# Embedding gather, three feature-interaction layers and a dense scoring tower

A Trainium2 kernel in raw Bass, and a series of changes to it. Each change is traced through the code, then its result is given.

The batch of 512 runs as four blocks of 128 samples, each with four macros of 32, sixteen tiles of eight and 40 slots per macro; the `body` of the PE, the scalar and the vector engine issues its share of each slot, and the pool engine's goes tile by tile. The pool engine gathers the next block's embeddings and adds scaled products, while the PE fills the four-bank ring `p_u` with ten quads per tile, of which the scalar engine scales the even ones and the vector engine chains the odd ones. Between quads the engines prepare the next macro through `p_sel`, `z0` and `p_x1`. `layer2` and `keep_g` fill `g_all`, and in macro 0 of the following block, or after the loop for the last block, the tower turns it into outputs through the single bank `p_z`. Counting semaphores order every hand-over, and each wait stands in its engine's program at the slot where the work is issued.

## The inputs

The reference program's inputs, by name, type and shape:

~~~text
dense_ctx: float32 [512, 16]
ids: int32 [512, 39]
tbl_0: float32 [12500, 16]
tbl_1: float32 [1000, 16]
tbl_2: float32 [125000, 16]
tbl_3: float32 [1000, 16]
tbl_4: float32 [125000, 16]
tbl_5: float32 [12500, 16]
tbl_6: float32 [1000, 16]
tbl_7: float32 [125000, 16]
tbl_8: float32 [12500, 16]
tbl_9: float32 [1000, 16]
tbl_10: float32 [12500, 16]
tbl_11: float32 [125000, 16]
tbl_12: float32 [125000, 16]
tbl_13: float32 [125000, 16]
tbl_14: float32 [1250, 16]
tbl_15: float32 [1000, 16]
tbl_16: float32 [125000, 16]
tbl_17: float32 [1000, 16]
tbl_18: float32 [1250, 16]
tbl_19: float32 [12500, 16]
tbl_20: float32 [125000, 16]
tbl_21: float32 [12500, 16]
tbl_22: float32 [125000, 16]
tbl_23: float32 [125000, 16]
tbl_24: float32 [1000, 16]
tbl_25: float32 [1000, 16]
tbl_26: float32 [125000, 16]
tbl_27: float32 [1000, 16]
tbl_28: float32 [1250, 16]
tbl_29: float32 [125000, 16]
tbl_30: float32 [12500, 16]
tbl_31: float32 [125000, 16]
tbl_32: float32 [12500, 16]
tbl_33: float32 [12500, 16]
tbl_34: float32 [12500, 16]
tbl_35: float32 [125000, 16]
tbl_36: float32 [12500, 16]
tbl_37: float32 [12500, 16]
tbl_38: float32 [1000, 16]
W_top1: float32 [400, 512]
b_top1: float32 [512]
W_top2: float32 [512, 256]
b_top2: float32 [256]
W_top3: float32 [256, 1]
L0_rec_W0: float32 [128, 1521]
L0_rec_b0: float32 [128]
L0_rec_W1: float32 [128, 4992]
L0_rec_b1: float32 [128]
L0_rec_W2: float32 [128, 4992]
L0_rec_b2: float32 [128]
~~~

## The kernel

This version passes the check below.

~~~python
import concourse.bass as bass
from concourse import mybir
from contextlib import ExitStack
FP32 = mybir.dt.float32
FP32R = mybir.dt.float32r
BF16 = mybir.dt.bfloat16
INT32 = mybir.dt.int32
ALU = mybir.AluOpType
ACT = mybir.ActivationFunctionType
AX = mybir.AxisListType
B, F, D, H, CTX = 512, 39, 16, 128, 16
TOP1, TOP2 = 512, 256
BLOCK_B, MACRO_B, TILE_B = 128, 32, 8
BLOCKS = B // BLOCK_B
MACROS = BLOCK_B // MACRO_B
TILES = MACRO_B // TILE_B
COLS = MACRO_B * D
SHIFTS = (F + 1) // 2
STACK = 3
ROWS = STACK * F
GROUPS = -(-SHIFTS // STACK)
GROUP_ROWS = [F * min(STACK, SHIFTS - STACK * k) for k in range(GROUPS)]
QUADS = 10
S_COLUMNS, S_FACTOR = 3, 5
S_PAIR = [7 + 3 * k for k in range(GROUPS)]
S_ADD = [s + 5 for s in S_PAIR]
S_SPLIT, S_TRANSPOSE = 27, (31, 35)
Q_LAYER2 = 3
S_Z3, S_Z3_STEP, S_H1, S_H2, S_Y = 16, 5, 26, 30, 34
QUAD_J = [list(range(36, 39))] + [list(range(4 * q, 4 * q + 4)) for q in range(9)]
SLOTS = TILES * QUADS
RING = 4
GJ = F + 1
C1 = TOP1 // 128
C2 = TOP2 // 128
W1_PARTS = 3
U_BLOCK = MACROS * SLOTS
TILES_BLOCK = MACROS * TILES
GATHER_BLOCK = 16 * F
CHAIN_TILE = 20
A_TILE = 5
GATHER_TILES = 10
SUM_TILE = 4
def need(engine, sem, value):
    if isinstance(value, int) and value <= 0:
        return
    engine.wait_ge(sem, value)
def build(nc, tables, ids, consts_bf, mask_d, w0_d, w1_d, w2_d, b1_d, cols_d, wt1_d, wt2_d, ctx_d, out):
    with ExitStack() as ctx:
        def sb(name, shape, dt=FP32):
            return ctx.enter_context(nc.sbuf_tensor(name, shape, dt))
        def bank(name):
            return ctx.enter_context(nc.psum_tensor(name, [128, 512], FP32))
        def sem(name):
            return ctx.enter_context(nc.semaphore(name))
        idx = sb("idx", [128, F], INT32)
        emb = sb("emb", [128, F * D])
        rest = sb("rest", [128, D, F])
        parts = sb("parts", [128, D, ROWS], BF16)
        x0s = sb("x0s", [ROWS, BLOCK_B, D], BF16)
        consts = sb("consts", [128, 128 + (GROUPS + 1) * ROWS + F], BF16)
        ident = consts[:, 0:128]
        sel_a_w = consts[0:ROWS, 128:128 + ROWS]
        sel_b_w = [consts[0:ROWS, 128 + (k + 1) * ROWS:128 + (k + 1) * ROWS + GROUP_ROWS[k]]
                   for k in range(GROUPS)]
        sel_i = consts[0:ROWS, 128 + (GROUPS + 1) * ROWS:128 + (GROUPS + 1) * ROWS + F]
        mask = sb("mask", [128, TILE_B])
        w0ab = sb("w0ab", [ROWS, 2, GROUPS, H])
        w0 = sb("w0", [ROWS, GROUPS, H])
        w1h = sb("w1h", [H, F * H], FP32R)
        w1l = sb("w1l", [H, F * H], FP32R)
        w2 = sb("w2", [H, F, H])
        g_all = sb("g_all", [H, GJ, BLOCK_B])
        w1_raw = g_all[:, 0:F, :].rearrange("k j h -> k (j h)")
        b1 = sb("b1", [128, H])
        cols = sb("cols", [128, C1 + 2 * C2 + 2])
        b2d = sb("b2d", [128, 1])
        wt1 = sb("wt1", [128, 3, TOP1])
        wt1c = sb("wt1c", [CTX, TOP1])
        wt2 = sb("wt2", [128, C1, TOP2])
        ctxt = sb("ctxt", [CTX, B])
        fac_a = sb("fac_a", [ROWS, COLS])
        z0 = sb("z0", [ROWS, 2, COLS])
        x1f = sb("x1f", [H, COLS])
        x1h = sb("x1h", [H, 2, COLS], FP32R)
        x1l = sb("x1l", [H, 2, COLS], FP32R)
        x0t = sb("x0t", [128, 2, TILES, GJ])
        bd = sb("bd", [128, TILES, TILE_B, GJ])
        start = sb("start", [128, 2, 3, H])
        prod = sb("prod", [128, 2, 4, 4 * H])
        psum_a = sb("psum_a", [128, 2, 4 * H])
        chain = sb("chain", [128, 2, 4, H])
        total = sb("total", [128, 2, 4 * H])
        half = sb("half", [128, 2 * H])
        x2t = sb("x2t", [128, 2, H])
        z1 = sb("z1", [H, B])
        z2 = sb("z2", [H, BLOCK_B])
        z3 = sb("z3", [H, BLOCK_B])
        h1 = sb("h1", [128, C1, BLOCK_B])
        h2 = sb("h2", [128, C2, BLOCK_B])
        y = sb("y", [1, B])
        bt1 = [cols[:, c:c + 1] for c in range(C1)]
        bt2 = [cols[:, C1 + c:C1 + c + 1] for c in range(C2)]
        wt3 = [cols[:, C1 + C2 + c:C1 + C2 + c + 1] for c in range(C2)]
        b0 = cols[:, C1 + 2 * C2:C1 + 2 * C2 + 1]
        b2 = cols[:, C1 + 2 * C2 + 1:C1 + 2 * C2 + 2]
        p_u = [bank(f"p_u{i}") for i in range(RING)]
        p_sel = bank("p_sel")
        p_x1 = bank("p_x1")
        p_g = bank("p_g")
        p_z = bank("p_z")
        p_tr = p_z[0:ROWS, :].bitcast(BF16)
        idx_in = sem("idx_in")
        consts_in = sem("consts_in")
        mask_in = sem("mask_in")
        w0_in = sem("w0_in")
        w1_in = [sem(f"w1_in{i}") for i in range(W1_PARTS)]
        w2_in = sem("w2_in")
        b1_in = sem("b1_in")
        cols_in = sem("cols_in")
        tower_in = sem("tower_in")
        gathered = sem("gathered")
        ones_set = sem("ones_set")
        w0_summed = sem("w0_summed")
        w1h_made = sem("w1h_made")
        w1l_made = sem("w1l_made")
        b2d_made = sem("b2d_made")
        split_step = sem("split_step")
        tr_full = sem("tr_full")
        x0s_made = sem("x0s_made")
        xt_full = sem("xt_full")
        x0t_made = sem("x0t_made")
        a_full = sem("a_full")
        a_made = sem("a_made")
        b_full = sem("b_full")
        z0_made = sem("z0_made")
        l0_added = sem("l0_added")
        x1f_made = sem("x1f_made")
        x1h_made = sem("x1h_made")
        x1l_made = sem("x1l_made")
        z1_made = sem("z1_made")
        bd_made = sem("bd_made")
        u_full = sem("u_full")
        a_scaled = sem("a_scaled")
        chained = sem("chained")
        summed = sem("summed")
        halved = sem("halved")
        x2_made = sem("x2_made")
        g_full = sem("g_full")
        g_kept = sem("g_kept")
        z3_full = sem("z3_full")
        z3_made = sem("z3_made")
        h1_full = sem("h1_full")
        h1_made = sem("h1_made")
        h2_full = sem("h2_full")
        h2_made = sem("h2_made")
        y_full = sem("y_full")
        y_made = sem("y_made")
        stored = sem("stored")
        block = ctx.enter_context(nc.Block())
        def over_blocks(engine, body):
            body(0, False, True)
            with engine.Fori(1, BLOCKS - 1) as n:
                body(n, True, True)
            body(BLOCKS - 1, True, False)
        @block.sync
        def _(sp):
            sp.dma_start(idx[:], ids[0]).then_inc(idx_in, 16)
            sp.dma_start(consts[:], consts_bf).then_inc(consts_in, 16)
            step = F * H // W1_PARTS
            for i in range(W1_PARTS):
                sp.dma_start(w1_raw[:, i * step:(i + 1) * step], w1_d[:, i * step:(i + 1) * step]).then_inc(w1_in[i], 16)
            sp.dma_start(w0ab[:].rearrange("p a k h -> p (a k h)"), w0_d).then_inc(w0_in, 16)
            sp.dma_start(cols[:], cols_d).then_inc(cols_in, 16)
            sp.dma_start(mask[:], mask_d).then_inc(mask_in, 16)
            sp.dma_start(b1[:], b1_d).then_inc(b1_in, 16)
            sp.dma_start(w2[:].rearrange("k j h -> k (j h)"), w2_d).then_inc(w2_in, 16)
            sp.dma_start(wt1[:], wt1_d[0:3 * 128, :].rearrange("(c p) n -> p c n", p=128)).then_inc(tower_in, 16)
            sp.dma_start(wt1c[:], wt1_d[3 * 128:3 * 128 + CTX, :]).then_inc(tower_in, 16)
            sp.dma_start(wt2[:], wt2_d.rearrange("(c p) n -> p c n", p=128)).then_inc(tower_in, 16)
            sp.dma_start(ctxt[:], ctx_d).then_inc(tower_in, 16)
            with sp.Fori(1, BLOCKS) as n:
                sp.wait_ge(gathered, n * GATHER_BLOCK)
                sp.dma_start(idx[:], ids[n]).then_inc(idx_in, 16)
            sp.wait_ge(y_made, BLOCKS)
            sp.dma_start(out.rearrange("b a -> a b"), y[:]).then_inc(stored, 16)
            sp.wait_ge(stored, 16)
        @block.gpsimd
        def _(pool):
            def gather(f):
                nc.gpsimd.indirect_dma_start(
                    out=emb[:, f * D:(f + 1) * D], out_offset=None, in_=tables[f],
                    in_offset=bass.IndirectOffsetOnAxis(ap=idx[:, 0 + f:f + 1], axis=0)).then_inc(gathered, 16)
            def body(n, has_prev, has_next):
                sent = 0
                for tt in range(TILES_BLOCK):
                    T = n * TILES_BLOCK + tt
                    p = tt % 2
                    if has_next and tt == 0:
                        pool.wait_ge(idx_in, 16 * n + 32)
                        pool.wait_ge(split_step, 4 * n + 4)
                    pool.wait_ge(a_scaled, A_TILE * T + 3)
                    need(pool, summed, SUM_TILE * (T - 1))
                    nc.gpsimd.tensor_tensor(out=psum_a[:, p, :], in0=prod[:, p, 0, :], in1=prod[:, p, 1, :],
                                            op=ALU.add).then_inc(summed, 1)
                    if has_next:
                        upto = min(F, -(-F * (tt + 1) // GATHER_TILES))
                        while sent < upto:
                            gather(sent)
                            sent += 1
                    for i in (2, 3):
                        pool.wait_ge(a_scaled, A_TILE * T + 2 + i)
                        pool.wait_ge(summed, SUM_TILE * T + i - 1)
                        nc.gpsimd.tensor_tensor(out=psum_a[:, p, :], in0=psum_a[:, p, :], in1=prod[:, p, i, :],
                                                op=ALU.add).then_inc(summed, 1)
                    pool.wait_ge(summed, SUM_TILE * T + 3)
                    pool.wait_ge(chained, CHAIN_TILE * (T + 1))
                    need(pool, halved, T - 1)
                    nc.gpsimd.tensor_tensor(out=total[:, p, :], in0=psum_a[:, p, :],
                                            in1=chain[:, p].rearrange("p a h -> p (a h)"),
                                            op=ALU.add).then_inc(summed, 1)
            pool.wait_ge(idx_in, 16)
            for f in range(F):
                gather(f)
            over_blocks(pool, body)
        @block.scalar
        def _(act):
            def evac_tr(n, r):
                need(act, b_full, MACROS * GROUPS * n)
                need(act, xt_full, MACROS * n)
                act.wait_ge(tr_full, 2 * n + r + 1)
                nc.scalar.activation(x0s[:, :, 8 * r:8 * r + 8],
                                     p_tr.rearrange("p (d b) -> p b d", d=8), ACT.Copy).then_inc(x0s_made, 1)
            def evac_x0t(M, par):
                act.wait_ge(xt_full, M + 1)
                need(act, chained, CHAIN_TILE * TILES * (M - 1))
                need(act, a_scaled, A_TILE * TILES * (M - 1))
                need(act, bd_made, TILES * (M - 1))
                nc.scalar.activation(x0t[:, par, :, 0:F],
                                     p_sel[:, 0:TILES * GJ].rearrange("p (t j) -> p t j", j=GJ)[:, :, 0:F],
                                     ACT.Copy).then_inc(x0t_made, 1)
            def evac_a(M):
                act.wait_ge(a_full, M + 1)
                need(act, z0_made, GROUPS * M)
                nc.scalar.activation(fac_a[:], p_sel[0:ROWS, :], ACT.Copy).then_inc(a_made, 1)
            def evac_x1(M, par):
                act.wait_ge(l0_added, GROUPS * (M + 1))
                need(act, z1_made, M)
                need(act, x1l_made, M)
                need(act, x1h_made, M)
                nc.scalar.activation(x1f[:], p_x1[:], ACT.Identity, bias=b0).then_inc(x1f_made, 1)
            def make_x1h(M, par):
                act.wait_ge(x1f_made, M + 1)
                need(act, u_full, SLOTS * (M - 1))
                nc.scalar.activation(x1h[:, par, :], x1f[:], ACT.Copy).then_inc(x1h_made, 1)
            def keep_g(T, tt):
                act.wait_ge(g_full, T + 1)
                nc.scalar.activation(g_all[:, :, TILE_B * tt:TILE_B * (tt + 1)],
                                     p_g[:, 0:TILE_B * GJ].rearrange("h (b j) -> h j b", j=GJ),
                                     ACT.Copy).then_inc(g_kept, 1)
            def scale_quad(T, tt, q):
                p, par, t = tt % 2, (tt // TILES) % 2, tt % TILES
                act.wait_ge(u_full, QUADS * T + q + 1)
                if q == 0:
                    need(act, chained, CHAIN_TILE * (T - 2) + 4)
                    dst = start[:, p].rearrange("p a h -> p (a h)")
                else:
                    need(act, summed, SUM_TILE * (T - 2) + 3)
                    dst = prod[:, p, q // 2 - 1, :]
                u = p_u[(QUADS * tt + q) % RING]
                for i, j in enumerate(QUAD_J[q]):
                    last = nc.scalar.activation(dst[:, i * H:(i + 1) * H], u[:, i * H:(i + 1) * H], ACT.Copy,
                                                scale=x0t[:, par, t, j:j + 1])
                last.then_inc(a_scaled, 1)
            def tower_z(n):
                act.wait_ge(z3_full, n + 1)
                need(act, h1_full, n)
                nc.scalar.activation(z3[:], p_z[:, 0:BLOCK_B], ACT.Identity, bias=b2d[:]).then_inc(z3_made, 1)
                act.wait_ge(g_kept, TILES_BLOCK * (n + 1))
                nc.scalar.activation(z2[:], g_all[:, F, :], ACT.Copy).then_inc(z3_made, 1)
            def tower_h1(n):
                act.wait_ge(h1_full, n + 1)
                need(act, h2_full, n)
                for c in range(C1):
                    nc.scalar.activation(h1[:, c, :], p_z[:, c * BLOCK_B:(c + 1) * BLOCK_B], ACT.Relu,
                                         bias=bt1[c]).then_inc(h1_made, 1)
            def tower_h2(n):
                act.wait_ge(h2_full, n + 1)
                need(act, y_full, n)
                for c in range(C2):
                    nc.scalar.activation(h2[:, c, :], p_z[:, c * BLOCK_B:(c + 1) * BLOCK_B], ACT.Relu,
                                         bias=bt2[c]).then_inc(h2_made, 1)
            def tower_y(n):
                act.wait_ge(y_full, n + 1)
                nc.scalar.activation(y[0:1, bass.ds(BLOCK_B * n, BLOCK_B)], p_z[0:1, 0:BLOCK_B],
                                     ACT.Copy).then_inc(y_made, 1)
            def body(n, has_prev, has_next):
                for m in range(MACROS):
                    M = n * MACROS + m
                    prepares = has_next or m < MACROS - 1
                    act.wait_ge(x0t_made, M + 1)
                    for s in range(SLOTS):
                        tt = m * TILES + s // QUADS
                        q = s % QUADS
                        T = n * TILES_BLOCK + tt
                        if q % 2 == 0:
                            scale_quad(T, tt, q)
                        if has_next and m == MACROS - 2 and s - 1 in S_TRANSPOSE:
                            evac_tr(n + 1, S_TRANSPOSE.index(s - 1))
                        if prepares and s == S_COLUMNS + 1:
                            evac_x0t(M + 1, (m + 1) % 2)
                        if prepares and s == S_FACTOR + 1:
                            evac_a(M + 1)
                        if prepares and s == S_ADD[-1] + 1:
                            evac_x1(M + 1, (m + 1) % 2)
                            make_x1h(M + 1, (m + 1) % 2)
                        if q == Q_LAYER2 + 1 and (has_prev or tt > 1):
                            if tt == 2:
                                need(act, z3_made, 2 * n)
                            keep_g(T - 2, (tt - 2) % TILES_BLOCK)
                        if has_prev and m == 0:
                            if s == S_Z3 + 7:
                                tower_z(n - 1)
                            if s == S_H1 + 1:
                                tower_h1(n - 1)
                            if s == S_H2 + 1:
                                tower_h2(n - 1)
                            if s == S_Y + 1:
                                tower_y(n - 1)
            step = F * H // W1_PARTS
            for i in range(W1_PARTS):
                act.wait_ge(w1_in[i], 16)
                nc.scalar.activation(w1h[:, i * step:(i + 1) * step], w1_raw[:, i * step:(i + 1) * step],
                                     ACT.Copy).then_inc(w1h_made, 1)
            act.wait_ge(cols_in, 16)
            nc.scalar.mul(b2d[:], b2, float(D)).then_inc(b2d_made, 1)
            act.wait_ge(b2d_made, 1)
            act.wait_ge(ones_set, 1)
            evac_tr(0, 0)
            evac_tr(0, 1)
            evac_x0t(0, 0)
            evac_a(0)
            evac_x1(0, 0)
            make_x1h(0, 0)
            act.wait_ge(w1l_made, W1_PARTS)
            over_blocks(act, body)
            n = BLOCKS - 1
            for tt in (TILES_BLOCK - 2, TILES_BLOCK - 1):
                keep_g(TILES_BLOCK * n + tt, tt)
            tower_z(n)
            tower_h1(n)
            tower_h2(n)
            tower_y(n)
        @block.vector
        def _(dve):
            def split_block(n):
                rows = emb[:].rearrange("p (j d) -> p d j", d=D)
                dve.wait_ge(gathered, GATHER_BLOCK * (n + 1))
                need(dve, tr_full, 2 * n)
                nc.vector.tensor_copy(parts[:, :, 0:F], rows).then_inc(split_step, 1)
                dve.wait_ge(split_step, 4 * n + 1)
                nc.vector.tensor_tensor(out=rest[:], in0=rows, in1=parts[:, :, 0:F],
                                        op=ALU.subtract).then_inc(split_step, 1)
                dve.wait_ge(split_step, 4 * n + 2)
                nc.vector.tensor_copy(parts[:, :, F:2 * F], rest[:]).then_inc(split_step, 1)
                dve.wait_ge(split_step, 4 * n + 3)
                nc.vector.tensor_tensor(out=parts[:, :, 2 * F:3 * F], in0=rest[:], in1=parts[:, :, F:2 * F],
                                        op=ALU.subtract).then_inc(split_step, 1)
            def product(M, k):
                rows = GROUP_ROWS[k]
                dve.wait_ge(a_made, M + 1)
                dve.wait_ge(b_full, GROUPS * M + k + 1)
                need(dve, l0_added, GROUPS * M + max(k - 1, 0))
                nc.vector.tensor_tensor(out=z0[0:rows, k % 2, :], in0=p_sel[0:rows, :], in1=fac_a[0:rows, :],
                                        op=ALU.mult).then_inc(z0_made, 1)
            def make_x1l(M, par):
                dve.wait_ge(x1h_made, M + 1)
                need(dve, u_full, SLOTS * (M - 1))
                nc.vector.tensor_tensor(out=x1l[:, par, :], in0=x1f[:], in1=x1h[:, par, :].bitcast(FP32),
                                        op=ALU.subtract).then_inc(x1l_made, 1)
                nc.vector.tensor_reduce(out=z1[:, bass.ds(M * MACRO_B, MACRO_B)],
                                        in_=x1f[:].rearrange("h (b d) -> h b d", d=D),
                                        op=ALU.add, axis=AX.X).then_inc(z1_made, 1)
            def make_bd(T, tt):
                par, t = (tt // TILES) % 2, tt % TILES
                need(dve, g_full, T - 3)
                nc.vector.tensor_tensor(
                    out=bd[:, t], in0=x0t[:, par, t].unsqueeze(1).to_broadcast([128, TILE_B, GJ]),
                    in1=mask[:].unsqueeze(2).to_broadcast([128, TILE_B, GJ]), op=ALU.mult).then_inc(bd_made, 1)
            def chain_quad(T, tt, q):
                p, par, t = tt % 2, (tt // TILES) % 2, tt % TILES
                k = q // 2
                dve.wait_ge(u_full, QUADS * T + q + 1)
                if k == 0:
                    dve.wait_ge(a_scaled, A_TILE * T + 1)
                    need(dve, summed, SUM_TILE * (T - 1))
                u = p_u[(QUADS * tt + q) % RING]
                for i, j in enumerate(QUAD_J[q]):
                    if k == 0:
                        add = b1[:] if i == 0 else start[:, p, i - 1, :]
                    else:
                        add = chain[:, p, i, :]
                        dve.wait_ge(chained, CHAIN_TILE * T + 4 * (k - 1) + i + 1)
                    nc.vector.scalar_tensor_tensor(
                        out=chain[:, p, i, :], in0=u[:, i * H:(i + 1) * H], scalar=x0t[:, par, t, j:j + 1],
                        in1=add, op0=ALU.mult, op1=ALU.add).then_inc(chained, 1)
            def fold_half(T, p):
                dve.wait_ge(summed, SUM_TILE * (T + 1))
                need(dve, x2_made, T)
                nc.vector.tensor_tensor(out=half[:], in0=total[:, p, 0:2 * H], in1=total[:, p, 2 * H:4 * H],
                                        op=ALU.add).then_inc(halved, 1)
            def fold_x2(T, p):
                dve.wait_ge(halved, T + 1)
                need(dve, g_full, T - 1)
                nc.vector.tensor_tensor(out=x2t[:, p, :], in0=half[:, 0:H], in1=half[:, H:2 * H],
                                        op=ALU.add).then_inc(x2_made, 1)
            def body(n, has_prev, has_next):
                for m in range(MACROS):
                    M = n * MACROS + m
                    prepares = has_next or m < MACROS - 1
                    dve.wait_ge(x0t_made, M + 1)
                    for s in range(SLOTS):
                        tt = m * TILES + s // QUADS
                        q = s % QUADS
                        T = n * TILES_BLOCK + tt
                        if q % 2 == 1:
                            chain_quad(T, tt, q)
                        if q == 9:
                            make_bd(T, tt)
                        if q == 5 and (has_prev or tt > 0):
                            fold_half(T - 1, (tt + 1) % 2)
                        if q == 7 and (has_prev or tt > 0):
                            fold_x2(T - 1, (tt + 1) % 2)
                        if has_next and m == MACROS - 2 and s == S_SPLIT:
                            split_block(n + 1)
                        for k in range(GROUPS):
                            if prepares and s == S_PAIR[k] + 1:
                                product(M + 1, k)
                        if prepares and s == S_ADD[-1] + 2:
                            make_x1l(M + 1, (m + 1) % 2)
            nc.vector.memset(x0t[:], 1.0).then_inc(ones_set, 1)
            dve.wait_ge(w0_in, 16)
            nc.vector.tensor_tensor(out=w0[:], in0=w0ab[:, 0], in1=w0ab[:, 1], op=ALU.add).then_inc(w0_summed, 1)
            step = F * H // W1_PARTS
            for i in range(W1_PARTS):
                dve.wait_ge(w1h_made, i + 1)
                nc.vector.tensor_tensor(out=w1l[:, i * step:(i + 1) * step], in0=w1_raw[:, i * step:(i + 1) * step],
                                        in1=w1h[:, i * step:(i + 1) * step].bitcast(FP32),
                                        op=ALU.subtract).then_inc(w1l_made, 1)
            dve.wait_ge(mask_in, 16)
            dve.wait_ge(b1_in, 16)
            split_block(0)
            for k in range(GROUPS):
                product(0, k)
            make_x1l(0, 0)
            over_blocks(dve, body)
            T = TILES_BLOCK * BLOCKS - 1
            fold_half(T, T % 2)
            fold_x2(T, T % 2)
        @block.tensor
        def _(pe):
            def transposes(n, r):
                pe.wait_ge(split_step, 4 * n + 4)
                need(pe, x0s_made, 2 * n + r)
                need(pe, y_made, n - 1)
                for d in range(8):
                    last = nc.tensor.transpose(p_tr[:, 128 * d:128 * (d + 1)], parts[:, 8 * r + d, :], ident)
                last.then_inc(tr_full, 1)
            def columns_on_partitions(n, m, M):
                pe.wait_ge(x0s_made, 2 * n + 2)
                need(pe, z0_made, GROUPS * M)
                for t in range(TILES):
                    b = m * MACRO_B + t * TILE_B
                    last = nc.tensor.matmul(p_sel[:, t * GJ:t * GJ + F],
                                            x0s[:, b:b + TILE_B, :].rearrange("p b d -> p (b d)"), sel_i,
                                            start=True, stop=True)
                last.then_inc(xt_full, 1)
            def x0_cols(m):
                return x0s[:, m * MACRO_B:(m + 1) * MACRO_B, :].rearrange("p b d -> p (b d)")
            def select_a(M, m):
                pe.wait_ge(x0t_made, M + 1)
                nc.tensor.matmul(p_sel[0:ROWS, :], sel_a_w, x0_cols(m), start=True, stop=True).then_inc(a_full, 1)
            def select_b(M, m, k):
                if k == 0:
                    pe.wait_ge(a_made, M + 1)
                else:
                    pe.wait_ge(z0_made, GROUPS * M + k)
                nc.tensor.matmul(p_sel[0:GROUP_ROWS[k], :], sel_b_w[k], x0_cols(m),
                                 start=True, stop=True).then_inc(b_full, 1)
            def add_group(M, k):
                pe.wait_ge(z0_made, GROUPS * M + k + 1)
                if k == 0:
                    need(pe, x1f_made, M)
                nc.tensor.matmul(p_x1[:], w0[0:GROUP_ROWS[k], k, :], z0[0:GROUP_ROWS[k], k % 2, :],
                                 start=(k == 0), stop=(k == GROUPS - 1)).then_inc(l0_added, 1)
            def quad(T, tt, q):
                par, t = (tt // TILES) % 2, tt % TILES
                if q % 2 == 0:
                    need(pe, a_scaled, A_TILE * T + q // 2 - 1)
                else:
                    need(pe, chained, CHAIN_TILE * T + 4 * (q // 2 - 1))
                js = QUAD_J[q]
                u = p_u[(QUADS * tt + q) % RING][:, 0:len(js) * H]
                xh = x1h[:, par, t * 128:(t + 1) * 128]
                xl = x1l[:, par, t * 128:(t + 1) * 128]
                wh = w1h[:, js[0] * H:(js[-1] + 1) * H]
                wl = w1l[:, js[0] * H:(js[-1] + 1) * H]
                nc.tensor.matmul(u, xh, wh, start=True, stop=False)
                nc.tensor.matmul(u, xh, wl, start=False, stop=False)
                nc.tensor.matmul(u, xl, wh, start=False, stop=True).then_inc(u_full, 1)
            def layer2(T, tt):
                t, p = tt % TILES, tt % 2
                pe.wait_ge(x2_made, T + 1)
                pe.wait_ge(bd_made, T + 1)
                need(pe, g_kept, T)
                nc.tensor.matmul(p_g[:, 0:TILE_B * GJ], x2t[:, p, :], bd[:, t].rearrange("p b j -> p (b j)"),
                                 start=True, stop=True).then_inc(g_full, 1)
            def tower_z3(n, j0, j1):
                if j0 == 0:
                    pe.wait_ge(g_kept, TILES_BLOCK * (n + 1))
                    pe.wait_ge(w2_in, 16)
                for j in range(j0, j1):
                    last = nc.tensor.matmul(p_z[:, 0:BLOCK_B], w2[:, j, :], g_all[:, j, :],
                                            start=(j == 0), stop=(j == F - 1))
                if j1 == F:
                    last.then_inc(z3_full, 1)
            def tower_1(n):
                pe.wait_ge(z3_made, 2 * (n + 1))
                pe.wait_ge(tower_in, 64)
                pe.wait_ge(z1_made, MACROS * (n + 1))
                for c in range(C1):
                    o = p_z[:, c * BLOCK_B:(c + 1) * BLOCK_B]
                    w = slice(c * 128, (c + 1) * 128)
                    nc.tensor.matmul(o, wt1[:, 0, w], z1[:, bass.ds(BLOCK_B * n, BLOCK_B)], start=True, stop=False)
                    nc.tensor.matmul(o, wt1[:, 1, w], z2[:], start=False, stop=False)
                    nc.tensor.matmul(o, wt1[:, 2, w], z3[:], start=False, stop=False)
                    last = nc.tensor.matmul(o, wt1c[:, w], ctxt[:, bass.ds(BLOCK_B * n, BLOCK_B)],
                                            start=False, stop=True)
                last.then_inc(h1_full, 1)
            def tower_2(n):
                pe.wait_ge(h1_made, C1 * (n + 1))
                for c in range(C2):
                    for i in range(C1):
                        last = nc.tensor.matmul(p_z[:, c * BLOCK_B:(c + 1) * BLOCK_B], wt2[:, i, c * 128:(c + 1) * 128],
                                                h1[:, i, :], start=(i == 0), stop=(i == C1 - 1))
                last.then_inc(h2_full, 1)
            def tower_3(n):
                pe.wait_ge(h2_made, C2 * (n + 1))
                for i in range(C2):
                    last = nc.tensor.matmul(p_z[0:1, 0:BLOCK_B], wt3[i], h2[:, i, :], start=(i == 0), stop=(i == C2 - 1))
                last.then_inc(y_full, 1)
            def prepare(n, m, M, s):
                if s == S_COLUMNS:
                    columns_on_partitions(n, m, M)
                if s == S_FACTOR:
                    select_a(M, m)
                for k in range(GROUPS):
                    if s == S_ADD[k]:
                        add_group(M, k)
                    if s == S_PAIR[k]:
                        select_b(M, m, k)
            def body(n, has_prev, has_next):
                for m in range(MACROS):
                    M = n * MACROS + m
                    pe.wait_ge(x1h_made, M + 1)
                    pe.wait_ge(x1l_made, M + 1)
                    for s in range(SLOTS):
                        tt = m * TILES + s // QUADS
                        q = s % QUADS
                        T = n * TILES_BLOCK + tt
                        if m < MACROS - 1:
                            prepare(n, m + 1, M + 1, s)
                        elif has_next:
                            prepare(n + 1, 0, M + 1, s)
                        if has_next and m == MACROS - 2 and s in S_TRANSPOSE:
                            transposes(n + 1, S_TRANSPOSE.index(s))
                        if q == Q_LAYER2 and (has_prev or tt > 1):
                            layer2(T - 2, (tt - 2) % TILES_BLOCK)
                        if has_prev and m == 0:
                            if S_Z3 <= s < S_Z3 + 8:
                                tower_z3(n - 1, S_Z3_STEP * (s - S_Z3), min(F, S_Z3_STEP * (s - S_Z3 + 1)))
                            if s == S_H1:
                                tower_1(n - 1)
                            if s == S_H2:
                                tower_2(n - 1)
                            if s == S_Y:
                                tower_3(n - 1)
                        quad(T, tt, q)
            pe.wait_ge(consts_in, 16)
            pe.wait_ge(w0_summed, 1)
            transposes(0, 0)
            transposes(0, 1)
            columns_on_partitions(0, 0, 0)
            select_a(0, 0)
            for k in range(GROUPS):
                select_b(0, 0, k)
                add_group(0, k)
            pe.wait_ge(w1l_made, W1_PARTS)
            over_blocks(pe, body)
            n = BLOCKS - 1
            T = TILES_BLOCK * BLOCKS - 1
            for tt in (TILES_BLOCK - 2, TILES_BLOCK - 1):
                layer2(TILES_BLOCK * n + tt, tt)
            tower_z3(n, 0, F)
            tower_1(n)
            tower_2(n)
            tower_3(n)
def _stacked_selectors(np):
    picks = []
    for k in range(-1, GROUPS):
        m = np.zeros((128, ROWS), np.float32)
        for r in range(ROWS):
            shift = 0 if k < 0 else STACK * k + r // F
            m[np.arange(STACK) * F + (r % F + shift) % F, r] = 1
        picks.append(m)
    plain = np.zeros((128, F), np.float32)
    for j in range(F):
        plain[np.arange(STACK) * F + j, j] = 1
    return np.concatenate([np.eye(128, dtype=np.float32), *picks, plain], axis=1)
def kernel(**inputs):
    import ml_dtypes
    import numpy as np
    import concourse.bacc as bacc
    from concourse.bass_utils import run_bass_kernel_spmd
    x = {k: np.asarray(v) for k, v in inputs.items()}
    f32 = np.float32
    shift = np.arange(SHIFTS)[:, None]
    j = np.arange(F)[None, :]
    k = (j + shift) % F
    w0 = x["L0_rec_W0"].reshape(H, F, F)
    w0ab = np.zeros((STACK * GROUPS, F, 2, H), f32)
    w0ab[:SHIFTS, :, 0] = w0[:, j + 0 * shift, k].transpose(1, 2, 0)
    w0ab[1:SHIFTS, :, 1] = w0[:, k[1:], (j + 0 * shift)[1:]].transpose(1, 2, 0)
    w0ab = w0ab.reshape(GROUPS, ROWS, 2, H).transpose(1, 2, 0, 3).reshape(ROWS, 2 * GROUPS * H)
    w_j = {n: x[f"L0_rec_W{n}"].reshape(H, F, H).transpose(2, 1, 0).reshape(H, F * H) for n in (1, 2)}
    cols = np.concatenate([x["b_top1"].reshape(C1, 128).T, x["b_top2"].reshape(C2, 128).T,
                           x["W_top3"].reshape(C2, 128).T, x["L0_rec_b0"][:, None], x["L0_rec_b2"][:, None]], axis=1)
    arrays = {
        "ids": x["ids"].reshape(BLOCKS, BLOCK_B, F),
        "consts": _stacked_selectors(np).astype(ml_dtypes.bfloat16),
        "mask": (np.arange(128)[:, None] // D == np.arange(TILE_B)[None, :]).astype(f32),
        "w0ab": w0ab, "w1": w_j[1], "w2": w_j[2],
        "b1": np.broadcast_to(x["L0_rec_b1"], (128, H)),
        "cols": cols, "wt1": x["W_top1"], "wt2": x["W_top2"], "ctx": x["dense_ctx"].T,
    }
    arrays = {k + "_in": np.ascontiguousarray(v) for k, v in arrays.items()}
    tables = {f"tbl_{f}": np.ascontiguousarray(x[f"tbl_{f}"]) for f in range(F)}
    nc = bacc.Bacc("TRN2", target_bir_lowering=False, num_devices=1)
    def declare(name, a):
        return nc.dram_tensor(name, a.shape, mybir.dt.from_np(a.dtype), kind="ExternalInput").ap()
    table_aps = [declare(name, a) for name, a in tables.items()]
    args = [declare(name, a) for name, a in arrays.items()]
    out = nc.dram_tensor("out", (B, 1), FP32, kind="ExternalOutput").ap()
    build(nc, table_aps, *args, out)
    result = run_bass_kernel_spmd(nc, [{**tables, **arrays}], core_ids=[0])
    return result.results[0]["out"]
~~~

## The check

Each version is built for the chip and then run in the instruction-level simulator with its race detector on. The run must end, and the outputs must be finite and agree with the reference within bounds. A version can fail by a data race (a PSUM bank conflict among them), a semaphore race, a deadlock, NaN or inf, wrong values, a read of memory that it has not written, or a refusal by the build. The simulator fills memory that was never written with NaN and refuses most reads of bytes that still belong to an earlier tile.

## Change 1, to the kernel above

~~~diff
--- before.py
+++ after.py
@@ -21,7 +21,7 @@
 GROUPS = -(-SHIFTS // STACK)
 GROUP_ROWS = [F * min(STACK, SHIFTS - STACK * k) for k in range(GROUPS)]
 QUADS = 10
-S_COLUMNS, S_FACTOR = 3, 5
+S_COLUMNS, S_FACTOR = 1, 4
 S_PAIR = [7 + 3 * k for k in range(GROUPS)]
 S_ADD = [s + 5 for s in S_PAIR]
 S_SPLIT, S_TRANSPOSE = 27, (31, 35)
@@ -303,30 +303,30 @@
                         tt = m * TILES + s // QUADS
                         q = s % QUADS
                         T = n * TILES_BLOCK + tt
-                        if q % 2 == 0:
-                            scale_quad(T, tt, q)
-                        if has_next and m == MACROS - 2 and s - 1 in S_TRANSPOSE:
-                            evac_tr(n + 1, S_TRANSPOSE.index(s - 1))
-                        if prepares and s == S_COLUMNS + 1:
+                        if has_next and m == MACROS - 2 and s in S_TRANSPOSE:
+                            evac_tr(n + 1, S_TRANSPOSE.index(s))
+                        if prepares and s == S_COLUMNS:
                             evac_x0t(M + 1, (m + 1) % 2)
-                        if prepares and s == S_FACTOR + 1:
+                        if prepares and s == S_FACTOR:
                             evac_a(M + 1)
-                        if prepares and s == S_ADD[-1] + 1:
+                        if prepares and s == S_ADD[-1]:
                             evac_x1(M + 1, (m + 1) % 2)
                             make_x1h(M + 1, (m + 1) % 2)
-                        if q == Q_LAYER2 + 1 and (has_prev or tt > 1):
+                        if q == Q_LAYER2 and (has_prev or tt > 1):
                             if tt == 2:
                                 need(act, z3_made, 2 * n)
                             keep_g(T - 2, (tt - 2) % TILES_BLOCK)
                         if has_prev and m == 0:
                             if s == S_Z3 + 7:
                                 tower_z(n - 1)
-                            if s == S_H1 + 1:
+                            if s == S_H1:
                                 tower_h1(n - 1)
-                            if s == S_H2 + 1:
+                            if s == S_H2:
                                 tower_h2(n - 1)
-                            if s == S_Y + 1:
+                            if s == S_Y:
                                 tower_y(n - 1)
+                        if q % 2 == 0:
+                            scale_quad(T, tt, q)
             step = F * H // W1_PARTS
             for i in range(W1_PARTS):
                 act.wait_ge(w1_in[i], 16)
@@ -423,8 +423,6 @@
                         tt = m * TILES + s // QUADS
                         q = s % QUADS
                         T = n * TILES_BLOCK + tt
-                        if q % 2 == 1:
-                            chain_quad(T, tt, q)
                         if q == 9:
                             make_bd(T, tt)
                         if q == 5 and (has_prev or tt > 0):
@@ -434,10 +432,12 @@
                         if has_next and m == MACROS - 2 and s == S_SPLIT:
                             split_block(n + 1)
                         for k in range(GROUPS):
-                            if prepares and s == S_PAIR[k] + 1:
+                            if prepares and s == S_PAIR[k]:
                                 product(M + 1, k)
-                        if prepares and s == S_ADD[-1] + 2:
+                        if prepares and s == S_ADD[-1] + 1:
                             make_x1l(M + 1, (m + 1) % 2)
+                        if q % 2 == 1:
+                            chain_quad(T, tt, q)
             nc.vector.memset(x0t[:], 1.0).then_inc(ones_set, 1)
             dve.wait_ge(w0_in, 16)
             nc.vector.tensor_tensor(out=w0[:], in0=w0ab[:, 0], in1=w0ab[:, 1], op=ALU.add).then_inc(w0_summed, 1)
~~~

The change moves `columns_on_partitions` and `select_a` to earlier slots, and makes the scalar and vector engines issue their evacuations, products and tower steps ahead of the slot's `scale_quad` or `chain_quad`. Two things are to be checked: whether `tower_z(n - 1)` is issued before the `z3_made` wait ahead of `keep_g` at `tt == 2`, and whether no evacuation waits on PE work that needs the same slot's `scale_quad`.

With `S_Z3` at 16, the test `if s == S_Z3 + 7:` puts `tower_z(n - 1)` in slot 23 of macro 0. The moved test `if q == Q_LAYER2 and (has_prev or tt > 1):` is true for tile 2 at q 3, which is slot 2·10 + 3 = 23 as well, and it stands above the tower tests. The scalar engine therefore meets `need(act, z3_made, 2 * n)` first. At n = 1 it asks for 2, and both increments for block 0 are the activations inside `tower_z(0)`, behind this wait in the same program.

The second place holds: in every slot the PE issues `quad` last. `evac_a` in slot 4 waits for `select_a`, which the PE issues before `quad` of slot 4, and that quad asks `a_scaled` only for 5T + 1, given by slot 0.

The PE runs on to slot 26, where `tower_1` asks for `pe.wait_ge(z3_made, 2 * (n + 1))`, the same 2. The vector engine then lacks quad 27. The scalar engine waits on its own later activations, and the others wait on it.

Verdict: it deadlocks.

Result: the version deadlocked.

~~~text
DeadlockException: Deadlock detected!
simulate(): machine quiescent with 5 timeline(s) still parked — deadlock:
  Core 0: ACT waits for an instruction of its own.
  The program has branches, so an instruction said to be still to come may never run.
  Core 0: ACT is stuck at I-2148 (EventSemaphore, just before kernel.py:258): z3_made (Sem141) is 0 and must be >= 2. ACT I-2154 (Activation, kernel.py:278) would add 1, but comes 3 instructions after this wait, on the same engine; 5 more instructions would add to it.
  Core 0: PL is stuck at I-641 (EventSemaphore, just before kernel.py:204): a_scaled (Sem133) is 92 and must be >= 93. ACT I-2006 (Activation, kernel.py:272) adds 1 on each pass of its loop, and ACT is stuck in that loop at I-2148; 159 more instructions would add to it.
[cut]
~~~

## Change 2, to the kernel above

~~~diff
--- before.py
+++ after.py
@@ -196,18 +196,18 @@
                 for tt in range(TILES_BLOCK):
                     T = n * TILES_BLOCK + tt
                     p = tt % 2
-                    if has_next and tt == 0:
-                        pool.wait_ge(idx_in, 16 * n + 32)
-                        pool.wait_ge(split_step, 4 * n + 4)
+                    if has_next:
+                        if tt == 0:
+                            pool.wait_ge(idx_in, 16 * n + 32)
+                            pool.wait_ge(split_step, 4 * n + 4)
+                        upto = min(F, -(-F * (tt + 1) // GATHER_TILES))
+                        while sent < upto:
+                            gather(sent)
+                            sent += 1
                     pool.wait_ge(a_scaled, A_TILE * T + 3)
                     need(pool, summed, SUM_TILE * (T - 1))
                     nc.gpsimd.tensor_tensor(out=psum_a[:, p, :], in0=prod[:, p, 0, :], in1=prod[:, p, 1, :],
                                             op=ALU.add).then_inc(summed, 1)
-                    if has_next:
-                        upto = min(F, -(-F * (tt + 1) // GATHER_TILES))
-                        while sent < upto:
-                            gather(sent)
-                            sent += 1
                     for i in (2, 3):
                         pool.wait_ge(a_scaled, A_TILE * T + 2 + i)
                         pool.wait_ge(summed, SUM_TILE * T + i - 1)
~~~

The change issues each tile's share of next-block gathers before the pool engine's first `psum_a` addition of that tile instead of after it. Two things are to be checked: whether every gather into `emb` follows both the `idx_in` count of its ids and the `split_step` count that ends the reads of `emb`, and whether the `gathered` total awaited by `split_block` is reached without work behind that wait.

The wait `pool.wait_ge(idx_in, 16 * n + 32)` asks for n + 2 loads of 16, so the load of `ids[n + 1]` is counted whole. `pool.wait_ge(split_step, 4 * n + 4)` asks for all four steps of `split_block(n)`, of which the first two read `rows`, the view of `emb`. Both waits still stand above the `while` loop at `tt == 0`, and the later tiles follow in the same program. Each next-block gather into `emb` is issued behind both counts.

At `tt` 9, `upto` is 39·10/10 = 39, so the last gathers go out ahead of tile 9's first addition. In front of them the pool engine finishes tile 8, which needs `a_scaled` 5T + 5, `chained` 20(T + 1) and `halved` T - 1. Tile 8 is slots 0 to 9 of macro 2, and the `halved` count closes with tile 6's `fold_half`.

`split_block(n + 1)` waits in slot 27, in tile 10. Everything the 39 gathers need is issued before that slot, and 39·16 = 624 completes `gathered`.

Verdict: it passes the check.

Result: the version passed the check.

## Change 3, to the kernel above

~~~diff
--- before.py
+++ after.py
@@ -21,12 +21,12 @@
 GROUPS = -(-SHIFTS // STACK)
 GROUP_ROWS = [F * min(STACK, SHIFTS - STACK * k) for k in range(GROUPS)]
 QUADS = 10
-S_COLUMNS, S_FACTOR = 3, 5
+S_COLUMNS, S_FACTOR = 1, 4
 S_PAIR = [7 + 3 * k for k in range(GROUPS)]
 S_ADD = [s + 5 for s in S_PAIR]
 S_SPLIT, S_TRANSPOSE = 27, (31, 35)
 Q_LAYER2 = 3
-S_Z3, S_Z3_STEP, S_H1, S_H2, S_Y = 16, 5, 26, 30, 34
+S_Z3, S_Z3_STEP, S_H1, S_H2, S_Y = 15, 5, 25, 29, 33
 QUAD_J = [list(range(36, 39))] + [list(range(4 * q, 4 * q + 4)) for q in range(9)]
 SLOTS = TILES * QUADS
 RING = 4
~~~

The change moves `columns_on_partitions` to slot 1, `select_a` to slot 4, and each tower step one slot earlier. Two things are to be checked: whether the `g_kept` count awaited by `tower_z3` at slot 15 comes from a `keep_g` that needs no later quad, and whether `p_sel` and the `x0t` half are free of their earlier readers when `columns_on_partitions` and `evac_x0t` write them.

`tower_z3(n - 1, ...)` at slot 15 asks `g_kept` for 16n. The sixteenth count of block n - 1 comes from `keep_g` in tile 1 at q 4, slot 14, behind `scale_quad` of that slot. That scaling needs `u_full` for quad 14, and `keep_g` needs `layer2` from slot 13. The PE issues both before it enters slot 15, so the count needs no later quad.

Call the prepared macro P; it is prepared while macro P - 1 runs. `columns_on_partitions` at slot 1 waits for `z0_made` 7P, so all seven `product` reads of `p_sel` for macro P - 1 are done; the last was issued at slot 26 of macro P - 2, or before the loop for P = 1. `evac_x0t` at slot 2 waits for `chained` 80(P - 1), `a_scaled` 20(P - 1) and `bd_made` 4(P - 1), which cover every reader of the same-parity half of `x0t`, all issued by slot 39 of macro P - 2.

`select_a` at slot 4 waits for `x0t_made`, raised in slot 2, and `tower_z` at slot 22 precedes the `keep_g` of slot 24.

Verdict: it passes the check.

Result: the version passed the check.

## Change 4, on top of change 3

~~~diff
--- before.py
+++ after.py
@@ -303,30 +303,30 @@
                         tt = m * TILES + s // QUADS
                         q = s % QUADS
                         T = n * TILES_BLOCK + tt
-                        if q % 2 == 0:
-                            scale_quad(T, tt, q)
-                        if has_next and m == MACROS - 2 and s - 1 in S_TRANSPOSE:
-                            evac_tr(n + 1, S_TRANSPOSE.index(s - 1))
-                        if prepares and s == S_COLUMNS + 1:
+                        if has_next and m == MACROS - 2 and s in S_TRANSPOSE:
+                            evac_tr(n + 1, S_TRANSPOSE.index(s))
+                        if prepares and s == S_COLUMNS:
                             evac_x0t(M + 1, (m + 1) % 2)
-                        if prepares and s == S_FACTOR + 1:
+                        if prepares and s == S_FACTOR:
                             evac_a(M + 1)
-                        if prepares and s == S_ADD[-1] + 1:
+                        if prepares and s == S_ADD[-1]:
                             evac_x1(M + 1, (m + 1) % 2)
                             make_x1h(M + 1, (m + 1) % 2)
-                        if q == Q_LAYER2 + 1 and (has_prev or tt > 1):
+                        if q == Q_LAYER2 and (has_prev or tt > 1):
                             if tt == 2:
                                 need(act, z3_made, 2 * n)
                             keep_g(T - 2, (tt - 2) % TILES_BLOCK)
                         if has_prev and m == 0:
                             if s == S_Z3 + 7:
                                 tower_z(n - 1)
-                            if s == S_H1 + 1:
+                            if s == S_H1:
                                 tower_h1(n - 1)
-                            if s == S_H2 + 1:
+                            if s == S_H2:
                                 tower_h2(n - 1)
-                            if s == S_Y + 1:
+                            if s == S_Y:
                                 tower_y(n - 1)
+                        if q % 2 == 0:
+                            scale_quad(T, tt, q)
             step = F * H // W1_PARTS
             for i in range(W1_PARTS):
                 act.wait_ge(w1_in[i], 16)
@@ -423,8 +423,6 @@
                         tt = m * TILES + s // QUADS
                         q = s % QUADS
                         T = n * TILES_BLOCK + tt
-                        if q % 2 == 1:
-                            chain_quad(T, tt, q)
                         if q == 9:
                             make_bd(T, tt)
                         if q == 5 and (has_prev or tt > 0):
@@ -434,10 +432,12 @@
                         if has_next and m == MACROS - 2 and s == S_SPLIT:
                             split_block(n + 1)
                         for k in range(GROUPS):
-                            if prepares and s == S_PAIR[k] + 1:
+                            if prepares and s == S_PAIR[k]:
                                 product(M + 1, k)
-                        if prepares and s == S_ADD[-1] + 2:
+                        if prepares and s == S_ADD[-1] + 1:
                             make_x1l(M + 1, (m + 1) % 2)
+                        if q % 2 == 1:
+                            chain_quad(T, tt, q)
             nc.vector.memset(x0t[:], 1.0).then_inc(ones_set, 1)
             dve.wait_ge(w0_in, 16)
             nc.vector.tensor_tensor(out=w0[:], in0=w0ab[:, 0], in1=w0ab[:, 1], op=ALU.add).then_inc(w0_summed, 1)
~~~

The change makes the scalar and vector engines issue evacuations, products and tower steps ahead of the slot's `scale_quad` or `chain_quad`, mostly one slot earlier. Two things are to be checked: whether `tower_z(n - 1)` is issued before the `z3_made` wait ahead of `keep_g` at `tt == 2`, and whether each `product` finds its `b_full` and `l0_added` counts reachable without the `chain_quad` now behind it.

In the version it starts from `S_Z3` is 15, so `if s == S_Z3 + 7:` gives slot 22 for `tower_z(n - 1)`. The moved `keep_g` test gives slot 23 for tile 2 at q 3. `need(act, z3_made, 2 * n)` thus stands one slot behind the two activations that raise `z3_made` to 2n, and those wait for `z3_full`, which the PE raises in slot 22 before that slot's quad.

`product(M + 1, k)` now runs in slot 7 + 3k, ahead of that slot's `chain_quad`. Its `b_full` count comes from `select_b`, which the PE issues in slot 7 + 3k before `quad`. For k of 2 and above, its `l0_added` count comes from `add_group(k - 2)` in slot 6 + 3k.

To reach slot 7 + 3k the PE needs quads through 6 + 3k and products of earlier slots. An odd quad asks `chained` only for the chain four slots back, and an even one asks `a_scaled` for the scale four slots back. All those are issued before the `chain_quad` now behind the product, so each count is reachable.

Verdict: it passes the check.

Result: the version passed the check.
